# A change to a kernel

A Trainium2 kernel in raw Bass. Each change is traced through the code before it is run; then its result is given, and at the end why.

## The inputs

From the reference program:

~~~python
kernel_name = 'mk_lm_tower_d2_tok_ids512_r4_52d6c5'
~~~

The reference program's inputs, by name, type and shape:

~~~text
x: int32 [4, 1024]
mask_BS_i1_0: int32 [4, 1024]
L0_tok_tok_emb: float32 [8000, 128]
L0_tok_pos_emb: float32 [1024, 128]
L0_tok_Wq: float32 [2, 128, 128]
L0_tok_Wk: float32 [2, 128, 128]
L0_tok_Wv: float32 [2, 128, 128]
L0_tok_Wo: float32 [2, 128, 128]
L0_tok_bo: float32 [2, 128]
L0_tok_ln1_g: float32 [2, 128]
L0_tok_ln1_b: float32 [2, 128]
L0_tok_ln2_g: float32 [2, 128]
L0_tok_ln2_b: float32 [2, 128]
L0_tok_W1: float32 [2, 128, 512]
L0_tok_b1: float32 [2, 512]
L0_tok_W2: float32 [2, 512, 128]
L0_tok_b2: float32 [2, 128]
L0_attn_gamma: float32 [128]
L0_attn_beta: float32 [128]
L0_attn_w_xyz: float32 [128, 384]
L0_attn_b_xyz: float32 [384]
L0_attn_w_end: float32 [128, 128]
L0_attn_b_end: float32 [128]
L0_ffn_Wr: float32 [8, 128]
L0_ffn_W1: float32 [8, 512, 128]
L0_ffn_W2: float32 [8, 128, 512]
L1_attn_Wq: float32 [128, 128]
L1_attn_Wk: float32 [128, 64]
L1_attn_Wv: float32 [128, 64]
L1_ffn_gate_w: float32 [128, 16]
L1_ffn_gate_b: float32 [16]
L1_ffn_shared_w1: float32 [128, 192]
L1_ffn_shared_b1: float32 [192]
L1_ffn_shared_w2: float32 [96, 128]
L1_ffn_shared_b2: float32 [128]
L1_ffn_shared_act: float32 [5]
L1_ffn_expert_w1: float32 [16, 128, 192]
L1_ffn_expert_b1: float32 [16, 192]
L1_ffn_expert_w2: float32 [16, 96, 128]
L1_ffn_expert_b2: float32 [16, 128]
L1_ffn_expert_act: float32 [16, 5]
~~~

## The kernel

This version passes the check below. Parts that the changes do not touch are left out, as marked.

~~~python
from contextlib import ExitStack
import numpy as np
import concourse.bass as bass
from concourse import mybir
F32 = mybir.dt.float32
BF16 = mybir.dt.bfloat16
F32R = mybir.dt.float32r
I32 = mybir.dt.int32
ALU = mybir.AluOpType
ACT = mybir.ActivationFunctionType
AX_X = mybir.AxisListType.X
P = 128
B, T = 4, 1024
N = B * T
CH = 512
NCH = N // CH
H, HD = 8, 16
U = B * H
VOCAB = 8000
LAYERS = 2
FF = 512
FB = FF // P
# ... lines 23 to 52 left out
    before = dict(calls=0, mx=0, red=0, sc=0, items=0, qk=0, chain=0, init=0, oev=0, stores=0, z=0, rest_v=0, rest_p=0, rest_n=0)
# ... lines 54 to 91 left out
def at(n, step=1):
    return (n + CREDIT) * step
def build(nc, A):
    with ExitStack() as ctx:
# ... lines 96 to 111 left out
        z_scr = [scratch(f"z_scr{x}", (U, HD, T)) for x in range(4)]
        g0_scr = scratch("g0_scr", (N // P, E0, P))
        g1_scr = scratch("g1_scr", (N // P, E1, P))
        xT = sb("xT", [P, N])
# ... lines 116 to 139 left out
        w_e1 = sb("w_e1", [P, E0, FF])
        w_e2 = sb("w_e2", [P, E0, FB, P])
# ... lines 142 to 147 left out
            def take(shape, dt=F32, parts=P):
                n = int(np.prod(shape))
                words = n if dt in (F32, I32) else (n + 1) // 2
                v = work[0:parts, used[0]:used[0] + words]
                used[0] += words
                assert used[0] <= WORK, used[0]
                if dt != F32:
                    v = v.bitcast(dt)
                if len(shape) == 2:
                    v = v.rearrange("p (a b) -> p a b", a=shape[0])
                if len(shape) == 3:
                    v = v.rearrange("p (a b c) -> p a b c", a=shape[0], b=shape[1])
                return v
            return take
        bank = ctx.enter_context(nc.psum_tensor("bank", [P, 8, CH], F32))
        s_const = sem("const_ready")
        s_w = sem("weights_in")
        s_wl = sem("layer_weights_in")
# ... lines 166 to 168 left out
        s_settled = sem("settled")
# ... lines 170 to 173 left out
        def settled(eng):
            eng.sem_inc(s_settled, 1)
# ... lines 176 to 190 left out
        take = area()
# ... lines 192 to 205 left out
        def em_sp(sp):
            sp.dma_start(em_tok, A["x"].rearrange("b (t p) -> (b t) p", p=P)).then_inc(EM["tok"], 16)
            sp.dma_start(em_pos, A["pos"].rearrange("(t p) d -> p t d", p=P)).then_inc(EM["pos"], 16)
            sp.dma_start(em_mi, A["mask"].partition_broadcast(P)).then_inc(EM["mask"], 16)
        def em_sp_mask(sp):
# ... lines 211 to 215 left out
            sp.wait_ge(EM["mask_out"], at(B * H, 16))
        def em_pool(pool):
            pool.wait_ge(EM["idx"], at(1))
            def body(b, p):
                settled(pool)
                pool.tensor_copy(em_cur[p], em_idx[:, bass.ds(b * TB, TB)]).then_inc(EM["cur"], 1)
                pool.wait_ge(EM["cur"], at(b + 1))
                settled(pool)
                for t in range(TB):
                    g, n = t % 4, b * TB + t
                    pool.wait_ge(EM["posed"], at(n + 1 - 4))
                    settled(pool)
                    pool.indirect_dma_start(out=em_row[g], out_offset=None, in_=A["tok"],
                                            in_offset=bass.IndirectOffsetOnAxis(ap=em_cur[p][:, t:t + 1], axis=0),
# ... lines 230 to 241 left out
        def em_dve(v):
# ... lines 243 to 245 left out
            v.tensor_scalar(em_neg, em_f, 0.0, float(VOCAB), ALU.is_lt, ALU.mult).then_inc(EM["idx_f"], 1)
            v.wait_ge(EM["idx_f"], at(2))
            v.tensor_tensor(em_f, em_f, em_neg, ALU.add).then_inc(EM["idx_f"], 1)
# ... lines 249 to 254 left out
            for b in range(B):
# ... lines 256 to 258 left out
            for b in range(B):
                for x in range(3):
                    v.tensor_scalar(em_mr[b][0:1, x, :], mask_f[0:1, b, :], -MASK_PARTS[x], MASK_PARTS[x],
                                    ALU.mult, ALU.add).then_inc(EM["mask_rows"], 1)
            v.wait_ge(EM["pos"], at(1, 16))
            def body(b, p):
                for t in range(TB):
# ... lines 266 to 268 left out
                    v.tensor_tensor(em_sum[g], em_row[g], em_pos[:, t, :], ALU.add).then_inc(EM["posed"], 1)
            em_batches(v, body)
        def em_act(act):
            def body(b, p):
                for t in range(TB):
                    g, n = t % 4, b * TB + t
                    act.wait_ge(EM["turned"], at(n + 1))
                    act.activation(xT[:, bass.ds(n * P, P)], bank[:, g, 0:P], ACT.Copy).then_inc(EM["copied"], 1)
            em_batches(act, body)
        take = area()
# ... lines 279 to 283 left out
        LN_NAMES = ["mean", "cent", "sq", "var", "log", "rstd", "vr", "vrr", "newton", "raw", "norm", "done"]
        def ln_pe(pe, S, base, src):
            for c in range(NCH):
                if c >= 4:
                    pe.wait_ge(S["cent"], at(base + c + 1 - 4))
                pe.matmul(bank[:, c % 4, :], mean_w[:, :], src[:, c * CH:(c + 1) * CH],
                          start=True, stop=True).then_inc(S["mean"], 1)
            for c in range(NCH):
                pe.wait_ge(S["sq"], at(base + c + 1))
                if c >= 4:
                    pe.wait_ge(S["vr"], at(base + c + 1 - 4))
                pe.matmul(bank[:, 4 + c % 4, :], mean_w[:, :], ln_sq[:, c % 4, :],
                          start=True, stop=True).then_inc(S["var"], 1)
        def ln_pool(pool, S, base):
            for c in range(NCH):
                t = ln_t[:, c, :]
                pool.wait_ge(S["vr"], at(base + c + 1))
                pool.tensor_tensor(t, t, ln_r[:, c, :], ALU.mult).then_inc(S["vrr"], 1)
                pool.wait_ge(S["vrr"], at(base + c + 1))
                settled(pool)
                pool.tensor_scalar(t, t, -0.5, 1.5, ALU.mult, ALU.add).then_inc(S["newton"], 1)
        def ln_dve(v, S, base, src, gained=False):
            def norm(c):
                v.wait_ge(S["newton"], at(base + c + 1))
                v.wait_ge(S["raw"], at(base + c + 1))
                out = ln_n[:, c, :] if gained else hT[:, c * CH:(c + 1) * CH]
                v.tensor_tensor(out, ln_n[:, c, :], ln_t[:, c, :], ALU.mult).then_inc(S["norm"], 1)
            for c in range(NCH):
                v.wait_ge(S["mean"], at(base + c + 1))
                v.tensor_tensor(ln_c[:, c, :], src[:, c * CH:(c + 1) * CH], bank[:, c % 4, :],
                                ALU.subtract).then_inc(S["cent"], 1)
            for c in range(NCH):
                v.wait_ge(S["rstd"], at(base + c + 1))
                v.scalar_tensor_tensor(out=ln_t[:, c, :], in0=bank[:, 4 + c % 4, :], scalar=EPS,
                                       in1=ln_r[:, c, :], op0=ALU.add, op1=ALU.mult).then_inc(S["vr"], 1)
                v.tensor_tensor(ln_n[:, c, :], ln_c[:, c, :], ln_r[:, c, :], ALU.mult).then_inc(S["raw"], 1)
# ... lines 320 to 326 stand in the diff
                               bias=gain[1], scale=gain[0]).then_inc(S["done"], 1)
            settled(act)
            act.preload_act_table_set("natural_log_exp_and_others")
            for c in range(NCH):
                act.wait_ge(S["cent"], at(base + c + 1))
                if c >= 4:
                    act.wait_ge(S["var"], at(base + c + 1 - 4))
                act.activation(ln_sq[:, c % 4, :], ln_c[:, c, :], ACT.Square).then_inc(S["sq"], 1)
            for c in range(NCH):
                act.wait_ge(S["var"], at(base + c + 1))
                act.activation(ln_r[:, c, :], bank[:, 4 + c % 4, :], ACT.Ln,
# ... lines 338 to 343 stand in the diff
                for c in range(NCH - 3, NCH):
                    apply(c)
        def qkv_buffers(g):
            take = area()
            r = dict()
# ... lines 349 to 353 left out
            r["v"] = [take([H, 12, HD]) for _ in range(2)]
# ... lines 355 to 359 left out
        QK_NAMES = ["h", "h_used", "mm", "evac", "two", "q", "chain", "pads"]
# ... lines 361 to 366 left out
        def batch_no(g, l, b):
            return (g["before"]["calls"] + l) * B + b
        def pairs(eng, body):
            with eng.Fori(0, B // 2 - 1) as i:
                for p in range(2):
                    body(i, p, True)
            for p in range(2):
                body(B // 2 - 1, p, p == 0)
        def wait_stored(eng, S, l, g, i, p):
            eng.wait_ge(S[f"stored{p}"], at(g["before"]["stores"] + (l * (B // 2) + i) * g["stores"], 16))
        def qkv_pool(pool, S, l, g):
            R = QB[g["mode"]]
            def prepare(i, p):
# ... lines 380 to 382 left out
                settled(pool)
                main = pool.tensor_scalar(R["h"][:, p, g["pad"]:g["pad"] + T], hT[:, bass.ds(b * T, T)], 1.0,
                                          None, ALU.mult)
# ... lines 386 to 389 left out
                pool.tensor_copy(R["h"][:, p, 0:g["pad"]],
                                 hT[:, bass.ds(b * T, 1)].broadcast_to([P, g["pad"]])).then_inc(S["h"], 1)
                pool.tensor_copy(R["h"][:, p, g["pad"] + T:g["nk"]],
                                 hT[:, bass.ds(b * T + T - 1, 1)].broadcast_to([P, g["nk"] - g["pad"] - T])
                                 ).then_inc(S["h"], 1)
            def body(i, p, more):
                if more:
                    prepare(i + p, 1 - p)
                for n, (kind, c, w) in enumerate(qkv_items(g)[:n_qk(g)]):
                    parts = R["qp" if kind == "q" else "kp"][p]
                    c0 = c + (g["pad"] if kind == "k" else 0)
                    pool.wait_ge(S["two"], at(g["before"]["qk"] + (l * B + 2 * i + p) * n_qk(g) + n + 1))
                    pool.tensor_tensor(parts[:, 2, c0:c0 + w], R["f"][:, n % 3, 0:w], parts[:, 1, c0:c0 + w],
# ... lines 403 to 405 left out
        def qkv_pe(pe, S, l, g, wq, wk, wv, wq2=None, wk2=None, bv=None):
            R = QB[g["mode"]]
            items = qkv_items(g)
            def body(i, p, more):
                b = 2 * i + p
                for n, (kind, c, w) in enumerate(items):
                    s = 2 * (n % 3)
                    m = g["before"]["items"] + (l * B + b) * len(items) + n
# ... lines 414 to 416 left out
                    if kind == "v":
                        for t in range(4):
                            hs = R["h"][:, p, (c + t) * g["qt"]:(c + t) * g["qt"] + P]
                            last = pe.matmul(bank[:, s, t * P:(t + 1) * P], hs, wv,
                                             start=True, stop=bv is None)
                            if bv is not None:
                                last = pe.matmul(bank[:, s, t * P:(t + 1) * P], ones_row[:, :], bv,
                                                 start=False, stop=True)
                    else:
                        x = hT[:, bass.ds(b * T + c, w)]
                        last = pe.matmul(bank[:, s, 0:w], wq if kind == "q" else wk, x,
                                         start=True, stop=True)
                        if wq2 is not None:
                            last = pe.matmul(bank[:, s + 1, 0:w], wq2 if kind == "q" else wk2,
                                             x, start=True, stop=True)
                    last.then_inc(S["mm"], 1)
                pe.wait_ge(S["mm"], at(m + 1))
                pe.sem_inc(S["h_used"], 1)
            pairs(pe, body)
        def qkv_act(act, S, l, g, bq=0.0, bk=0.0):
            R = QB[g["mode"]]
            items = qkv_items(g)
            def body(i, p, more):
                b = 2 * i + p
                for n, (kind, c, w) in enumerate(items):
                    s = n % 3
                    m = g["before"]["items"] + (l * B + b) * len(items) + n
                    act.wait_ge(S["mm"], at(m + 1))
# ... lines 445 to 450 left out
                    else:
                        act.wait_ge(S["q"], at(g["before"]["qk"] + (l * B + b) * n_qk(g) + (n + 1 - 3 if n >= 3 else 0)))
# ... lines 453 to 458 left out
        def qkv_dve(v, S, l, g):
# ... lines 460 to 467 left out
            def body(i, p, more):
                b = 2 * i + p
                count = [0]
                base = g["before"]["chain"] + (l * B + b) * g["links"]
                def link(ins):
                    ins.then_inc(S["chain"], 1)
                    count[0] += 1
                    v.wait_ge(S["chain"], at(base + count[0]))
                wait_stored(v, S, l, g, i, p)
                for n, (kind, c, w) in enumerate(items[:n_qk(g)]):
                    s = n % 3
                    f = R["f"][:, s, 0:w]
                    parts = R["qp" if kind == "q" else "kp"][p]
                    c0 = c + (g["pad"] if kind == "k" else 0)
                    v.wait_ge(S["evac"], at(g["before"]["items"] + (l * B + b) * len(items) + n + 1))
# ... lines 483 to 493 left out
                    v.tensor_copy(parts[:, 1, c0:c0 + w], f).then_inc(S["two"], 1)
            pairs(v, body)
        def qkv_sp(sp, S, l, g):
            R = QB[g["mode"]]
            items = qkv_items(g)
            if g["mode"] == "causal":
                sp.dma_start(R["cos"], A["cos"].rearrange("a p t -> p a t")).then_inc(S["rope"], 16)
                sp.dma_start(R["sin"], A["sin"].rearrange("a p t -> p a t")).then_inc(S["rope"], 16)
# ... lines 502 to 519 left out
            for p in range(2):
                wait_stored(sp, S, l, g, B // 2, p)
# ... lines 522 to 552 left out
        def scrambled(scr):
            return scr.rearrange("u d t -> u (d t)").rearrange("u (s h r) -> u s h r", s=8, h=HD)
# ... lines 555 to 584 left out
        def attn_sp(sp, S, l, g):
            R = AB[g["mode"]]
            def load(i, j, start=False):
                u, s = g["slots"] * i + j, slot_sem(S, "load", j)
                rows = g["score_rows"]
# ... lines 590 to 593 left out
                sp.dma_start(R["q"][0:STACK, j, :],
                             q_stack[bass.ds(u, 1), :, 0:g["nq"]].rearrange("u r t -> (u r) t")).then_inc(s, 16)
                sp.dma_start(R["k"][0:rows, j, :],
                             k_stack[bass.ds(u, 1), 0:rows, 0:g["nk"]].rearrange("u r t -> (u r) t")).then_inc(s, 16)
                sp.dma_start(R["vc"][:, j, :, :].rearrange("p t d -> p (t d)"),
                             v_flat[bass.ds(u, 1), :, 0:g["nt"] * HD].rearrange("u p x -> (u p) x")).then_inc(s, 16)
# ... lines 600 to 605 left out
            def store(i, j):
                u, s = g["slots"] * i + j, slot_sem(S, "z", j)
                sp.wait_ge(S["oev"], at(g["before"]["oev"] + (l * U + u + 1) * g["evacs"]))
                for x in g["z_parts"]:
# ... lines 610 to 613 left out
                    else:
                        sp.dma_start(z_scr[x][bass.ds(u, 1), :, :].rearrange("u d t -> (u d) t"), z).then_inc(s, 16)
# ... lines 616 to 637 left out
        def attn_pool(pool, S, l, g):
# ... lines 639 to 649 left out
            def values(i, j, fresh=False):
# ... lines 651 to 667 left out
                link(2, pool.tensor_tensor(R["vt"], v, vb[:, :, 0:HD], ALU.subtract))
                link(3, pool.tensor_copy(vb[:, :, HD:2 * HD], R["vt"]))
                link(4, pool.tensor_tensor(vb[:, :, 2 * HD:3 * HD], R["vt"], vb[:, :, HD:2 * HD], ALU.subtract))
                link(5, pool.tensor_copy(vr[:, :, 0:HD], vb[:, :, 0:HD]))
                pool.tensor_copy(vr[:, :, HD:2 * HD], R["vt"]).then_inc(S["vpad"], 1)
# ... lines 673 to 819 left out
        def attn_act(act, S, l, g):
            R = AB[g["mode"]]
            ring = 3 if g["mode"] == "window" else 4
            settled(act)
            act.preload_act_table(ACT.Exp)
            def exp(i, j, t):
# ... lines 826 to 835 left out
                act.activation(o, x, ACT.Exp, scale=SCALE).then_inc(S["exp"], 1)
# ... lines 837 to 861 left out
        def attn_dve(v, S, l, g):
# ... lines 863 to 884 left out
            def split(i, j):
# ... lines 886 to 889 left out
                if g["late"]:
                    v.tensor_scalar(rest, mt, -1.0, None, ALU.mult).then_inc(S["red"], 1)
                    return
                part = [R["ap"][0:g["nt"], j % 4, x, 0:g["qt"]] for x in range(3)]
                v.tensor_scalar(part[0], mt, -1.0, None, ALU.mult).then_inc(S["chain"], 1)
                v.wait_ge(S["chain"], at(3 * u + 1))
                v.scalar_tensor_tensor(out=rest, in0=mt, scalar=-1.0, in1=part[0], op0=ALU.mult,
# ... lines 897 to 920 left out
            for j in range(2):
                for s in range(len(MS)):
                    maximum(0, j, s)
                if j == 0 or not g["late"]:
                    split(0, j)
# ... lines 926 to 1000 stand in the diff
                                           op1=ALU.add).then_inc(S["x"], 1)
# ... lines 1002 to 1020 stand in the diff
        def ffn_pe(pe, S, l):
            def up(c, g):
                for k in range(FB):
                    pe.wait_ge(S["act"], at((l * NCH + c) * FB + k + 1 - 4))
                    pe.matmul(bank[:, k, :], w_tok1[:, k * P:(k + 1) * P], hT[:, bass.ds(c * CH, CH)],
                              start=True, stop=True).then_inc(S["up"], 1)
# ... lines 1027 to 1034 left out
            with pe.Fori(0, NCH // 2 - 1) as i:
# ... lines 1036 to 1042 left out
        def ffn_act(act, S, l):
            with act.Fori(0, NCH // 2) as i:
# ... lines 1045 to 1051 left out
        def ffn_dve(v, S, l):
            with v.Fori(0, NCH // 2) as i:
                for g in range(2):
                    v.wait_ge(S["down"], at(l * NCH + 2 * i + g + 1))
                    x = xT[:, bass.ds((2 * i + g) * CH, CH)]
                    v.scalar_tensor_tensor(out=x, in0=bank[:, 4 + g, :], scalar=vec_tok[:, 5:6], in1=x,
                                           op0=ALU.add, op1=ALU.add).then_inc(S["x"], 1)
        NT_ = N // P
        take = area()
# ... lines 1061 to 1064 left out
        GA_NAMES = ["mm", "lg", "turn", "tok", "chain", "shift", "exp", "gates", "rows", "copied"]
# ... lines 1066 to 1068 left out
        def gate_pe(pe, S, E, wr):
            with pe.Fori(0, NCH // 2) as i:
                for g in range(2):
                    n = 2 * i + g
                    pe.wait_ge(S["lg"], at(n + 1 - 2))
                    pe.matmul(bank[0:E, g, :], wr, hT[:, bass.ds(n * CH, CH)], start=True, stop=True
                              ).then_inc(S["mm"], 1)
                    pe.wait_ge(S["lg"], at(n + 1))
                    pe.wait_ge(S["tok"], at(n + 1 - 2))
                    settled(pe)
# ... lines 1079 to 1085 left out
            last.then_inc(S["rows"], 1)
        def gate_act(act, S, E, bias):
            with act.Fori(0, NCH // 2) as i:
                for g in range(2):
                    n = 2 * i + g
                    act.wait_ge(S["mm"], at(n + 1))
# ... lines 1092 to 1095 left out
            act.activation(key, key, ACT.Exp).then_inc(S["exp"], 1)
        def gate_dve(v, S, E):
# ... lines 1098 to 1105 left out
            def pick(one, source, top):
                link(v.tensor_reduce(top, source, AX_X, ALU.max))
                link(v.tensor_tensor(key, source, wide(top), ALU.is_equal))
                link(v.tensor_tensor(key, key, order, ALU.mult))
# ... lines 1110 to 1113 left out
            with v.Fori(0, NCH // 2) as i:
                for g in range(2):
                    n = 2 * i + g
                    v.wait_ge(S["turn"], at(n + 1))
                    v.tensor_copy(ga_buf[0][:, bass.ds(n * 4 * E, 4 * E)], bank[:, 2 + g, 0:4 * E]
# ... lines 1119 to 1121 left out
            link(v.tensor_scalar(w, first, -1.0, 1.0, ALU.mult, ALU.add))
            link(v.tensor_tensor(w, w, lt, ALU.mult))
# ... lines 1124 to 1132 left out
            v.tensor_tensor(w, key, wide(ga_m[3]), ALU.mult).then_inc(S["gates"], 1)
            v.wait_ge(S["rows"], at(1))
# ... lines 1135 to 1142 left out
        take = area()
# ... lines 1144 to 1191 left out
        def moe_dve(v, S):
            with v.Fori(0, NCH) as c:
                for e in range(E0):
# ... lines 1195 to 1198 left out
                    v.tensor_tensor(mo_t[:, e % 2, :], bank[:, 4 + e % 2, :], mo_g[:, e % 4, :],
                                    ALU.mult).then_inc(S["t"], 1)
                    v.wait_ge(S["t"], at(n + 1))
                    x = xT[:, bass.ds(c * CH, CH)]
                    v.tensor_tensor(x, x, mo_t[:, e % 2, :], ALU.add).then_inc(S["x"], 1)
# ... lines 1204 to 1207 left out
        take = area()
# ... lines 1209 to 1226 left out
        def rows(k):
# ... lines 1228 to 1249 left out
        def swi_sp(sp, S):
            for dst, src in ((sw_wg, A["sw1g"]), (sw_wu, A["sw1u"]), (sw_w2, A["sw2"]), (sw_p, A["sact"]),
                             (sw_eb[0:E2], A["sb2"])):
                sp.dma_start(dst, src).then_inc(S["w"], 16)
            sp.wait_ge(S["ones"], at(1))
            with sp.Fori(0, NCH) as c:
                sp.wait_ge(S["down"], at(c * KB))
                sp.dma_start(sw_cw[0:E1, :].rearrange("e (t q) -> e t q", t=4),
                             g1_scr[bass.ds(c * 4, 4), :, :].rearrange("t e q -> e t q")).then_inc(S["cw"], 16)
# ... lines 1259 to 1264 left out
        def swi_pool(pool, S):
            pool.memset(sw_cw[0:E2, :], 1.0).then_inc(S["ones"], 1)
            with pool.Fori(0, NCH) as c:
                for k in range(GB):
# ... lines 1269 to 1271 left out
                    pool.tensor_tensor(sw_u[:, k % 4, :], sw_u[:, k % 4, :], sw_g[:, k % 4, :],
                                       ALU.mult).then_inc(S["u"], 1)
        def swi_pe(pe, S):
            def hidden(c, k):
                m = rows(k)
                for x, (w, done, read) in enumerate(((sw_wg, S["hg"], S["gt"]), (sw_wu, S["hu"], S["ut"]))):
                    pe.wait_ge(read, over(c, k, 3))
                    pe.matmul(bank[0:m, 3 * x + k % 3, :], w[:, k * P:k * P + m],
                              hT[:, bass.ds(c * CH, CH)], start=True, stop=True).then_inc(done, 1)
# ... lines 1281 to 1301 left out
        def swi_act(act, S):
            act.wait_ge(S["prep"], at(1))
            act.activation(sw_c, sw_c, ACT.Exp, scale=-1.0).then_inc(S["prep"], 1)
            act.wait_ge(S["prep"], at(2))
            act.activation(sw_c, sw_c, ACT.Ln, bias=one_t[:, 0:1]).then_inc(S["prep"], 1)
# ... lines 1307 to 1315 left out
            def chunk(c, more):
                for k in range(KB):
# ... lines 1318 to 1324 left out
                    act.activation(sw_sg[0:m, slot(k, 2), :], sw_gg[0:m, slot(k, 4), :], ACT.Sigmoid,
                                   scale=sw_p[0:m, 2, k:k + 1]).then_inc(S["sg"], 1)
# ... lines 1327 to 1332 left out
        def swi_dve(v, S):
            raw = sw_p[:, 5:7, :]
# ... lines 1335 to 1338 left out
            v.scalar_tensor_tensor(out=sw_c, in0=raw, scalar=0.0, in1=sw_c, op0=ALU.max,
                                   op1=ALU.add).then_inc(S["prep"], 1)
            v.wait_ge(S["prep"], at(4))
            v.tensor_scalar(sw_n, sw_c, -1.0, None, ALU.mult).then_inc(S["prep"], 1)
            for x, part in enumerate((sw_n[:, 1, :], sw_c[:, 1, :], sw_p[:, 1, :])):
                v.wait_ge(S["prep"], at(5 + x))
                v.tensor_tensor(part, part, sw_p[:, 4, :], ALU.add).then_inc(S["prep"], 1)
            v.wait_ge(S["prep"], at(8))
            def clip(c, k):
                n, m = c * KB + k, rows(k)
# ... lines 1349 to 1356 left out
            def product(c, k):
                n, m = c * KB + k, rows(k)
                v.wait_ge(S["sg"], at(n + 1))
                v.scalar_tensor_tensor(out=sw_t[0:m, k % 2, :], in0=sw_sg[0:m, slot(k, 2), :],
                                       scalar=sw_p[0:m, 3, k:k + 1], in1=sw_gg[0:m, slot(k, 4), :],
                                       op0=ALU.mult, op1=ALU.mult).then_inc(S["t"], 1)
# ... lines 1363 to 1366 left out
                v.tensor_tensor(sw_o[0:m, k % 3, :], sw_t[0:m, k % 2, :], sw_u[0:m, slot(k, 4), :],
                                ALU.mult).then_inc(S["o"], 1)
            def chunk(c, more):
# ... lines 1370 to 1376 left out
                x = xT[:, bass.ds(c * CH, CH)]
                v.tensor_tensor(x, x, bank[:, 6, :], ALU.add).then_inc(S["x"], 1)
            clip(0, 0)
            clip(0, 1)
            with v.Fori(0, NCH - 1) as c:
                chunk(c, True)
            chunk(NCH - 1, False)
        take = area()
# ... lines 1385 to 1387 left out
        def fin_dve(v):
            with v.Fori(0, NCH // 2) as i:
                for g in range(2):
                    v.wait_ge(FI["turned"], at(2 * i + g + 1 - 2))
                    v.tensor_copy(fi_s[:, g, :], xT[:, bass.ds((2 * i + g) * CH, CH)]).then_inc(FI["staged"], 1)
        def fin_pe(pe):
            with pe.Fori(0, NCH // 2) as i:
# ... lines 1395 to 1400 left out
        def fin_act(act):
            with act.Fori(0, NCH // 2) as i:
# ... lines 1403 to 1406 left out
        def fin_sp(sp):
            with sp.Fori(0, NCH // 2) as i:
                for g in range(2):
                    sp.wait_ge(FI["copied"], at(2 * i + g + 1))
                    sp.dma_start(A["out"][bass.ds((2 * i + g) * CH, CH), :].rearrange("(t q) d -> q t d", q=P),
# ... lines 1412 to 1416 left out
        LN = sems("ln", LN_NAMES)
        QKV = sems("qkv", QK_NAMES, QK_DMA)
        AT = sems("attn", AT_NAMES, AT_DMA)
        OU = sems("out", OU_NAMES, OU_DMA)
# ... lines 1421 to 1428 left out
        def vt(i):
            return vec_tok[:, i:i + 1]
# ... lines 1431 to 1439 left out
        def _(sp):
            started(sp, 1)
            em_sp(sp)
            for dst, src in ((w_a0, A["a0_w"]), (vec_a0, A["a0_v"]), (bv_a0, A["a0_bv"]), (w_a1, A["a1_w"]),
                             (wr0, A["wr0"]), (wr1, A["wr1"]), (br1, A["br1"])):
# ... lines 1445 to 1452 stand in the diff
                    shape = "o p a b -> (o p) a b" if len(dst.shape) == 3 else "o p a -> (o p) a"
                    s = src[bass.ds(l, 1)]
                    sp.dma_start(dst[:], s.rearrange(shape)).then_inc(s_wl, 16)
                phase_end(sp, "ln1", l)
                qkv_sp(sp, QKV, l, win)
# ... lines 1458 to 1460 left out
                out_sp(sp, OU, l, parts=False)
                phase_end(sp, "out", l)
                phase_end(sp, "ln2", l)
                phase_end(sp, "ffn", l)
            phase_end(sp, "ln3")
            phase_end(sp, "res")
# ... lines 1467 to 1472 stand in the diff
            phase_end(sp, "out0")
            phase_end(sp, "ln5")
            gate_sp(sp, G0, E0, g0_scr)
            phase_end(sp, "gate0")
            moe_sp(sp, MO)
# ... lines 1478 to 1483 left out
            out_sp(sp, OU, LAYERS + 1, scramble=True)
# ... lines 1485 to 1492 left out
        def _(pool):
# ... lines 1494 to 1507 left out
            def keep(m, pattern, base, mult):
                return pool.affine_select(out=m, in_=m, compare_op=ALU.is_ge, fill=OUTSIDE, base=base,
                                          pattern=pattern, channel_multiplier=mult)
# ... lines 1511 to 1516 left out
            link(pool.affine_select(out=ident[:, :], in_=ident[:, :], compare_op=ALU.not_equal, fill=1.0,
                                    base=0, pattern=[[-1, P]], channel_multiplier=1))
            link(pool.affine_select(out=identb[:, :], in_=identb[:, :], compare_op=ALU.not_equal, fill=1.0,
                                    base=0, pattern=[[-1, P]], channel_multiplier=1))
            pool.sem_inc(s_const, 1)
            em_pool(pool)
            for j in range(SLOTS):
                for x in (2, 3):
                    pool.tensor_scalar(vr_all[:, j, :, x * HD:(x + 1) * HD],
                                       mean_w[:, :].rearrange("p (t d) -> p t d", d=HD), 0.0, float(x - 2),
                                       ALU.mult, ALU.add)
# ... lines 1528 to 1534 left out
            with pool.Fori(0, LAYERS) as l:
                ln_pool(pool, LN, l * (2 * NCH))
# ... lines 1537 to 1541 left out
                out_pool(pool, OU, l, parts=False)
                phase_end(pool, "out", l)
                ln_pool(pool, LN, l * (2 * NCH) + NCH)
                phase_end(pool, "ln2", l)
                phase_end(pool, "ffn", l)
            ln_pool(pool, LN, ln_at(4))
            phase_end(pool, "ln3")
            phase_end(pool, "res")
            ln_pool(pool, LN, ln_at(5))
# ... lines 1551 to 1555 left out
            out_pool(pool, OU, LAYERS)
            phase_end(pool, "out0")
            ln_pool(pool, LN, ln_at(6))
# ... lines 1559 to 1561 left out
            ln_pool(pool, LN, ln_at(7))
# ... lines 1563 to 1567 left out
            out_pool(pool, OU, LAYERS + 1)
            phase_end(pool, "out1")
            ln_pool(pool, LN, ln_at(8))
            phase_end(pool, "ln7")
            phase_end(pool, "gate1")
            swi_pool(pool, SW)
            phase_end(pool, "swi")
        @block.tensor
        def _(pe):
            started(pe, 2)
            pe.wait_ge(s_const, 2)
# ... lines 1579 to 1586 stand in the diff
                phase_end(pe, "qkv", l)
                attn_pe(pe, AT, l, win)
                phase_end(pe, "attn", l)
                out_pe(pe, OU, l, w_tok[:, 3, :])
                phase_end(pe, "out", l)
                ln_pe(pe, LN, l * (2 * NCH) + NCH, xT)
# ... lines 1593 to 1599 stand in the diff
            ln_pe(pe, LN, ln_at(5), hT)
            phase_end(pe, "ln4")
            qkv_pe(pe, QKV, 0, full, w_a0[:, 0, :], w_a0[:, 1, :], w_a0[:, 2, :], bv=bv_a0[:, :])
            phase_end(pe, "qkv0")
            attn_pe(pe, AT, 0, full)
            phase_end(pe, "attn0")
            out_pe(pe, OU, LAYERS, w_a0[:, 3, :])
            phase_end(pe, "out0")
            ln_pe(pe, LN, ln_at(6), xT)
# ... lines 1609 to 1614 stand in the diff
            phase_end(pe, "ln6")
            qkv_pe(pe, QKV, 0, causal, w_a1[:, 0, :], w_a1[:, 2, :], w_a1[:, 4, :],
                   wq2=w_a1[:, 1, :], wk2=w_a1[:, 3, :])
            phase_end(pe, "qkv1")
            attn_pe(pe, AT, 0, causal)
            phase_end(pe, "attn1")
            phase_end(pe, "out1")
            ln_pe(pe, LN, ln_at(8), xT)
# ... lines 1623 to 1629 left out
        def _(v):
# ... lines 1631 to 1633 left out
            with v.Fori(0, LAYERS) as l:
                ln_dve(v, LN, l * (2 * NCH), xT, gained=True)
                phase_end(v, "ln1", l)
                qkv_dve(v, QKV, l, win)
                phase_end(v, "qkv", l)
                attn_dve(v, AT, l, win)
                phase_end(v, "attn", l)
                out_dve(v, OU, l, vt(4), parts=False)
                phase_end(v, "out", l)
                ln_dve(v, LN, l * (2 * NCH) + NCH, xT, gained=True)
                phase_end(v, "ln2", l)
                ffn_dve(v, FT, l)
                phase_end(v, "ffn", l)
            v.wait_ge(s_w, 16 * 9)
            ln_dve(v, LN, ln_at(4), xT)
            phase_end(v, "ln3")
            with v.Fori(0, NCH) as c:
                x = xT[:, bass.ds(c * CH, CH)]
                v.tensor_tensor(x, x, hT[:, bass.ds(c * CH, CH)], ALU.add).then_inc(RE["x"], 1)
            v.wait_ge(RE["x"], at(NCH))
            phase_end(v, "res")
            ln_dve(v, LN, ln_at(5), hT, gained=True)
# ... lines 1656 to 1660 left out
            out_dve(v, OU, LAYERS, va(4))
            phase_end(v, "out0")
            ln_dve(v, LN, ln_at(6), xT)
# ... lines 1664 to 1668 left out
            ln_dve(v, LN, ln_at(7), xT)
# ... lines 1670 to 1674 left out
            out_dve(v, OU, LAYERS + 1, None, project=False)
            phase_end(v, "out1")
            ln_dve(v, LN, ln_at(8), xT)
# ... lines 1678 to 1682 left out
            fin_dve(v)
        @block.scalar
        def _(act):
            started(act, 4)
            em_act(act)
# ... lines 1688 to 1694 stand in the diff
                attn_act(act, AT, l, win)
                phase_end(act, "attn", l)
                out_act(act, OU, l, parts=False)
                phase_end(act, "out", l)
                ln_act(act, LN, l * (2 * NCH) + NCH, (vt(2), vt(3)))
                phase_end(act, "ln2", l)
                ffn_act(act, FT, l)
                phase_end(act, "ffn", l)
            act.wait_ge(s_w, 16 * 9)
            ln_act(act, LN, ln_at(4), None)
            phase_end(act, "ln3")
            phase_end(act, "res")
            ln_act(act, LN, ln_at(5), (va(0), va(1)))
            phase_end(act, "ln4")
            qkv_act(act, QKV, 0, full, bq=va(2), bk=va(3))
            phase_end(act, "qkv0")
            attn_act(act, AT, 0, full)
            phase_end(act, "attn0")
            out_act(act, OU, LAYERS)
            phase_end(act, "out0")
            ln_act(act, LN, ln_at(6), None)
# ... lines 1716 to 1720 left out
            ln_act(act, LN, ln_at(7), None)
# ... lines 1722 to 1726 left out
            out_act(act, OU, LAYERS + 1)
            phase_end(act, "out1")
            ln_act(act, LN, ln_at(8), None)
# ... lines 1730 to 1747 left out
def kernel(**inputs):
# ... lines 1749 to 1754 left out
    def blocks(rows):
        short = -len(rows) % P
        rows = np.concatenate([rows, np.zeros((short, rows.shape[1]), rows.dtype)])
        return rows.reshape(-1, P, rows.shape[1]).transpose(1, 0, 2)
# ... lines 1759 to 1761 left out
    twice = np.concatenate([np.arange(HD) + HD * (h // 2) for h in range(H)])
    twice_swap = np.concatenate([(np.arange(HD) ^ 1) + HD * (h // 2) for h in range(H)])
# ... lines 1764 to 1771 left out
    arrays = {
# ... lines 1773 to 1775 left out
        "tok_w2": x[t + "W2"].reshape(LAYERS, FB, P, P).transpose(0, 2, 1, 3),
        "tok_v": pack(x[t + "ln1_g"], x[t + "ln1_b"], x[t + "ln2_g"], x[t + "ln2_b"], x[t + "bo"], x[t + "b2"]),
        "tok_b1": x[t + "b1"].reshape(LAYERS, FB, P).transpose(0, 2, 1),
# ... lines 1779 to 1785 left out
        "e1": x[f + "W1"].transpose(2, 0, 1),
        "e2": x[f + "W2"].reshape(E0, P, FB, P).transpose(3, 0, 2, 1),
# ... lines 1788 to 1803 left out
    return r.results[0]["out"].reshape(B, T, P)
~~~

## The check

Each version is built for the chip and then run in the instruction-level simulator with its race detector on. The run must end, and the outputs must be finite and agree with the reference within bounds. A version can fail by a data race, a semaphore race, a deadlock, NaN or inf, wrong values, a read of memory that it has not written, or a refusal by the build. The simulator fills memory that was never written with NaN and refuses most reads of bytes that still belong to an earlier tile.

## Change 1, to the kernel above

~~~diff
--- before.py
+++ after.py
@@ -320,7 +320,7 @@
                 if c:
                     norm(c - 1)
             norm(NCH - 1)
-        def ln_act(act, S, base, gain):
+        def ln_act(act, S, base, gain, weights=None):
             def apply(c):
                 act.wait_ge(S["norm"], at(base + c + 1))
                 act.activation(hT[:, c * CH:(c + 1) * CH], ln_n[:, c, :], ACT.Identity,
@@ -338,6 +338,9 @@
                                bias=eps_t[:, 0:1]).then_inc(S["log"], 1)
                 act.wait_ge(S["log"], at(base + c + 1))
                 act.activation(ln_r[:, c, :], ln_r[:, c, :], ACT.Exp, scale=-0.5).then_inc(S["rstd"], 1)
+                if c == 3 and weights is not None:
+                    act.wait_ge(s_wl, weights)
+                    settled(act)
                 if gain is not None and c >= 3:
                     apply(c - 3)
             if gain is not None:
@@ -926,75 +929,80 @@
             rest_of(0, 0, 0)
             rest_of(0, 0, 1)
             walk(v, g, body)
+        OR = 4
         take = area()
-        ou_n = take([2, CH])
-        ou_n1 = take([2, CH])
-        ou_n2 = take([2, CH])
-        ou_d = take([2, CH])
-        ou_z = take([2, CH])
-        ou_r = take([2, CH])
-        ou_t = take([2, CH])
+        ou_n = take([OR, CH])
+        ou_n1 = take([OR, CH])
+        ou_n2 = take([OR, CH])
+        ou_d = take([OR, CH])
+        ou_z = take([OR, CH])
+        ou_r = take([OR, CH])
+        ou_t = take([OR, CH])
         OU_NAMES = ["n1", "n2", "log", "rec", "dr", "newton", "raw", "z", "mm", "x"]
-        OU_DMA = ["in0", "in1"]
-        def out_loads(l, b, parts):
-            if parts:
-                return 2 * LAYERS * B + 4 * ((l - LAYERS) * B + b)
-            return 2 * (l * B + b)
+        OU_DMA = ["in0", "in1", "in2", "in3"]
+        def out_in(S, l, c, parts):
+            uses = NCH // OR
+            before = 2 * uses * (LAYERS if parts else l) + (4 * uses * (l - LAYERS) if parts else 0)
+            return S[f"in{c % OR}"], at(before + (4 if parts else 2) * (c // OR + 1), 16)
         def out_sp(sp, S, l, scramble=False, parts=True):
-            with sp.Fori(0, B) as b:
-                for g in range(2):
-                    n = l * NCH + 2 * b + g
-                    sp.wait_ge(S["z"], at(n + 1 - 2))
-                    for buf, src in ((ou_d, z_scr[3]), (ou_n, z_scr[0]), (ou_n1, z_scr[1]), (ou_n2, z_scr[2]))[
-                            0:4 if parts else 2]:
-                        if scramble:
-                            rows = scrambled(src).rearrange("u s h r -> u (s h) r").rearrange(
-                                "(b k m) p r -> b m p k r", k=H // 2, m=2)
-                            sp.dma_start(buf[:, g, :].rearrange("p (k r) -> p k r", r=P),
-                                         rows[bass.ds(b, 1), g, :, :, :].rearrange("b p k r -> (b p) k r")
-                                         ).then_inc(S["in0"] if g == 0 else S["in1"], 16)
-                            continue
-                        sp.dma_start(buf[:, g, :], src[bass.ds(b * H, H), :, g * CH:(g + 1) * CH].rearrange(
-                            "u d t -> (u d) t")).then_inc(S["in0"] if g == 0 else S["in1"], 16)
+            for c in range(NCH):
+                b, g, s = c // 2, c % 2, S[f"in{c % OR}"]
+                if c >= OR:
+                    sp.wait_ge(S["z"], at(l * NCH + c + 1 - OR))
+                for buf, src in ((ou_d, z_scr[3]), (ou_n, z_scr[0]), (ou_n1, z_scr[1]), (ou_n2, z_scr[2]))[
+                        0:4 if parts else 2]:
+                    if scramble:
+                        rows = scrambled(src).rearrange("u s h r -> u (s h) r").rearrange(
+                            "(b k m) p r -> b m p k r", k=H // 2, m=2)
+                        sp.dma_start(buf[:, c % OR, :].rearrange("p (k r) -> p k r", r=P), rows[b, g, :, :, :]
+                                     ).then_inc(s, 16)
+                    else:
+                        sp.dma_start(buf[:, c % OR, :], src[b * H:(b + 1) * H, :, g * CH:(g + 1) * CH].rearrange(
+                            "u d t -> (u d) t")).then_inc(s, 16)
         def out_act(act, S, l, parts=True):
             settled(act)
             act.preload_act_table_set("natural_log_exp_and_others")
-            with act.Fori(0, B) as b:
-                for g in range(2):
-                    n = l * NCH + 2 * b + g
-                    act.wait_ge(S["in0"] if g == 0 else S["in1"], at(out_loads(l, b + 1, parts), 16))
-                    act.wait_ge(S["z"], at(n + 1 - 2))
-                    act.activation(ou_r[:, g, :], ou_d[:, g, :], ACT.Ln).then_inc(S["log"], 1)
-                    act.wait_ge(S["log"], at(n + 1))
-                    act.activation(ou_r[:, g, :], ou_r[:, g, :], ACT.Exp, scale=-1.0).then_inc(S["rec"], 1)
+            for c in range(NCH):
+                n, g = l * NCH + c, c % OR
+                act.wait_ge(*out_in(S, l, c, parts))
+                if c >= OR:
+                    act.wait_ge(S["z"], at(n + 1 - OR))
+                act.activation(ou_r[:, g, :], ou_d[:, g, :], ACT.Ln).then_inc(S["log"], 1)
+                act.wait_ge(S["log"], at(n + 1))
+                act.activation(ou_r[:, g, :], ou_r[:, g, :], ACT.Exp, scale=-1.0).then_inc(S["rec"], 1)
         def out_pool(pool, S, l, parts=True):
-            with pool.Fori(0, B) as b:
-                for g in range(2):
-                    n = l * NCH + 2 * b + g
-                    if parts:
-                        pool.wait_ge(S["in0"] if g == 0 else S["in1"], at(out_loads(l, b + 1, parts), 16))
-                        pool.tensor_tensor(ou_n[:, g, :], ou_n[:, g, :], ou_n1[:, g, :], ALU.add).then_inc(S["n1"], 1)
-                    pool.wait_ge(S["rec"], at(n + 1))
-                    pool.wait_ge(S["z"], at(n + 1 - 2))
-                    pool.tensor_tensor(ou_t[:, g, :], ou_d[:, g, :], ou_r[:, g, :], ALU.mult).then_inc(S["dr"], 1)
-                    pool.wait_ge(S["dr"], at(n + 1))
-                    settled(pool)
-                    pool.tensor_scalar(ou_t[:, g, :], ou_t[:, g, :], -1.0, 2.0, ALU.mult, ALU.add
-                                       ).then_inc(S["newton"], 1)
+            for c in range(NCH):
+                n, g = l * NCH + c, c % OR
+                if parts:
+                    pool.wait_ge(*out_in(S, l, c, parts))
+                    pool.tensor_tensor(ou_n[:, g, :], ou_n[:, g, :], ou_n1[:, g, :], ALU.add).then_inc(S["n1"], 1)
+                pool.wait_ge(S["rec"], at(n + 1))
+                if c >= OR:
+                    pool.wait_ge(S["z"], at(n + 1 - OR))
+                pool.tensor_tensor(ou_t[:, g, :], ou_d[:, g, :], ou_r[:, g, :], ALU.mult).then_inc(S["dr"], 1)
+                pool.wait_ge(S["dr"], at(n + 1))
+                settled(pool)
+                pool.tensor_scalar(ou_t[:, g, :], ou_t[:, g, :], -1.0, 2.0, ALU.mult, ALU.add
+                                   ).then_inc(S["newton"], 1)
         def out_dve(v, S, l, bias, project=True, parts=True):
-            def z(n, g):
+            def raw(c):
+                n, g = l * NCH + c, c % OR
                 if parts:
                     v.wait_ge(S["n1"], at(n + 1 - LAYERS * NCH))
                     v.tensor_tensor(ou_n[:, g, :], ou_n[:, g, :], ou_n2[:, g, :], ALU.add).then_inc(S["n2"], 1)
                     v.wait_ge(S["n2"], at(n + 1 - LAYERS * NCH))
                 v.wait_ge(S["rec"], at(n + 1))
-                v.wait_ge(S["mm"], at(n + 1 - 2))
+                if c >= OR:
+                    v.wait_ge(S["mm"], at(n + 1 - OR))
                 v.tensor_tensor(ou_z[:, g, :], ou_n[:, g, :], ou_r[:, g, :], ALU.mult).then_inc(S["raw"], 1)
+            def z(c):
+                n, g = l * NCH + c, c % OR
                 v.wait_ge(S["raw"], at(n + 1))
                 v.wait_ge(S["newton"], at(n + 1))
                 v.tensor_tensor(ou_z[:, g, :], ou_z[:, g, :], ou_t[:, g, :], ALU.mult).then_inc(S["z"], 1)
-            def add(n, g, c):
-                x = xT[:, bass.ds(c * CH, CH)]
+            def add(c):
+                n, g = l * NCH + c, c % OR
+                x = xT[:, c * CH:(c + 1) * CH]
                 if project:
                     v.wait_ge(S["mm"], at(n + 1))
                     v.scalar_tensor_tensor(out=x, in0=bank[:, g, :], scalar=bias, in1=x, op0=ALU.add,
@@ -1002,19 +1010,20 @@
                 else:
                     v.wait_ge(S["z"], at(n + 1))
                     v.tensor_tensor(x, x, ou_z[:, g, :], ALU.add).then_inc(S["mm"], 1)
-            with v.Fori(0, B) as b:
-                n = l * NCH + 2 * b
-                z(n, 0)
-                z(n + 1, 1)
-                add(n, 0, 2 * b)
-                add(n + 1, 1, 2 * b + 1)
+            for c in range(NCH + 3):
+                if c >= 3:
+                    add(c - 3)
+                if c < NCH:
+                    raw(c)
+                if 1 <= c <= NCH:
+                    z(c - 1)
         def out_pe(pe, S, l, wo):
-            with pe.Fori(0, B) as b:
-                for g in range(2):
-                    n = l * NCH + 2 * b + g
-                    pe.wait_ge(S["z"], at(n + 1))
-                    pe.wait_ge(S["x"], at(n + 1 - 2))
-                    pe.matmul(bank[:, g, :], wo, ou_z[:, g, :], start=True, stop=True).then_inc(S["mm"], 1)
+            for c in range(NCH):
+                n, g = l * NCH + c, c % OR
+                pe.wait_ge(S["z"], at(n + 1))
+                if c >= OR:
+                    pe.wait_ge(S["x"], at(n + 1 - OR))
+                pe.matmul(bank[:, g, :], wo, ou_z[:, g, :], start=True, stop=True).then_inc(S["mm"], 1)
         take = area()
         ff_r = take([2, FB, CH])
         FF_NAMES = ["up", "act", "down", "x"]
@@ -1445,8 +1454,6 @@
                 sp.dma_start(dst[:], src).then_inc(s_w, 16)
             em_sp_mask(sp)
             phase_end(sp, "em")
-            for dst, src in ((w_e1, A["e1"]), (w_e2, A["e2"])):
-                sp.dma_start(dst[:], src).then_inc(s_w, 16)
             with sp.Fori(0, LAYERS) as l:
                 for dst, src in ((w_tok, A["tok_w"]), (w_tok1, A["tok_w1"]), (w_tok2, A["tok_w2"]),
                                  (vec_tok, A["tok_v"]), (b1_tok, A["tok_b1"])):
@@ -1467,6 +1474,8 @@
             phase_end(sp, "ln4")
             qkv_sp(sp, QKV, 0, full)
             phase_end(sp, "qkv0")
+            for dst, src in ((w_e1, A["e1"]), (w_e2, A["e2"])):
+                sp.dma_start(dst[:], src).then_inc(s_w, 16)
             attn_sp(sp, AT, 0, full)
             phase_end(sp, "attn0")
             out_sp(sp, OU, LAYERS)
@@ -1579,8 +1588,6 @@
             em_pe(pe)
             phase_end(pe, "em")
             with pe.Fori(0, LAYERS) as l:
-                pe.wait_ge(s_wl, (l + 1) * 5 * 16)
-                settled(pe)
                 ln_pe(pe, LN, l * (2 * NCH), xT)
                 phase_end(pe, "ln1", l)
                 qkv_pe(pe, QKV, l, win, w_tok[:, 0, :], w_tok[:, 1, :], w_tok[:, 2, :])
@@ -1593,7 +1600,7 @@
                 phase_end(pe, "ln2", l)
                 ffn_pe(pe, FT, l)
                 phase_end(pe, "ffn", l)
-            pe.wait_ge(s_w, 16 * 9)
+            pe.wait_ge(s_w, 16 * 7)
             ln_pe(pe, LN, ln_at(4), xT)
             phase_end(pe, "ln3")
             phase_end(pe, "res")
@@ -1609,6 +1616,7 @@
             phase_end(pe, "ln5")
             gate_pe(pe, G0, E0, wr0[:, :])
             phase_end(pe, "gate0")
+            pe.wait_ge(s_w, 16 * 9)
             moe_pe(pe, MO)
             phase_end(pe, "moe")
             ln_pe(pe, LN, ln_at(7), xT)
@@ -1688,7 +1696,7 @@
             phase_end(act, "em")
             with act.Fori(0, LAYERS) as l:
                 act.wait_ge(s_wl, (l + 1) * 5 * 16)
-                ln_act(act, LN, l * (2 * NCH), (vt(0), vt(1)))
+                ln_act(act, LN, l * (2 * NCH), (vt(0), vt(1)), weights=(l + 1) * 5 * 16)
                 phase_end(act, "ln1", l)
                 qkv_act(act, QKV, l, win)
                 phase_end(act, "qkv", l)
~~~

### Trace

1. The hunks in order.
 - `ln_act` gains `weights=None`; at `c == 3` ACT waits on `s_wl` and calls `settled(act)`.
 - The out phase goes from 2 to `OR = 4` slots. `ou_n` to `ou_t` become `[4, CH]`, `in2`/`in3` are added, `out_in` replaces `out_loads`, the loops become Python loops over `c`, and PSUM banks 0-3 replace 0-1.
 - `out_dve` is split into `raw`, `z` and `add`, staggered; `out_pe` is unrolled.
 - SP: the loads of `w_e1` and `w_e2` (each `s_w` +16) leave the spot after `em` and go after `phase_end(sp, "qkv0")`.
 - PE: the per-layer `s_wl` wait and `settled(pe)` go; `s_w` at ln3 drops from `16 * 9` to `16 * 7`; `16 * 9` is waited before `moe_pe`.
 - ACT: the first `ln_act` of each layer passes `weights=(l + 1) * 5 * 16`.

2. `ln_act` and the removed PE wait. Could PE read `w_tok` before it lands? Five DMAs per layer raise `s_wl` by 80; ACT waits for 80 at l=0 and 160 at l=1, in full multiples. ACT keeps its own `act.wait_ge(s_wl, (l + 1) * 5 * 16)` ahead of `ln_act`, and only later does `apply` write hT. PE's ln1 matmuls use `mean_w` and `src`, not the layer weights. Its first use of `w_tok` is in `qkv_pe`, which also needs hT, written by ACT after that wait; `phase_end(pe, "ln1", l)` stands between. The body of `phase_end` is left out, but the passing kernel already needs some order from ACT's hT writes to PE's reads at this point. One `settled` leaves PE and one enters ACT per layer, so the number of increments of `s_settled` is unchanged.

3. Space for the out area. Seven tiles of 4 x 512 words make 14336 words. The ln buffers `ln_c`, `ln_r`, `ln_t`, `ln_n` are indexed by c up to 7 with 512 columns, so 4 x 8 x 512 = 16384 words, in an area bounded by the same `WORK`. The new area is smaller than one that already builds.

4. Counts in `out_in`. `uses` = 8 // 4 = 2. At l=0 without parts, c=0 gives `at(2, 16)` on `in0` and c=4 gives `at(4, 16)`. Two DMAs per chunk reach 2 and 4. At l=1 `before` = 4, so the targets are 6 and 8. With parts and l=2, `before` = 8, targets 12 and 16; at l=3 `before` = 16, targets 20 and 24. Four DMAs per chunk agree. Could the second round's DMAs fill the first round's count? SP issues c=4 after `sp.wait_ge(S["z"], at(l * NCH + 1))`, and z(0) needs newton(0) and raw(0). These need `rec`, which ACT produces only after waiting the full `in0` target, so increments of two rounds do not mix. With parts the pool also waits the target before n1.

5. Slot reuse. SP overwrites `ou_d` slot 0 at c=4 after z(0). Readers of the old bytes are ACT's Ln (before rec) and the pool's dr (before newton); z(0) waits newton. The DVE read of `ou_n` is raw(0), awaited by z(0) on `raw`. ACT rewrites `ou_r` after z(n-4), and the pool rewrites `ou_t` after z(n-4). `raw` rewrites `ou_z` after mm(n-4), the matmul that read it. Every reuse has its line.

6. `out_dve` order by hand. c=0: raw(0). c=1: raw(1), z(0). c=2: raw(2), z(1). c=3: add(0), raw(3), z(2). c=4: add(1), raw(4), z(3); raw(4) waits mm 1, which add(0) already needed. c=8: add(5), z(7). c=10: add(7). Could add(c-3) block on something DVE issues later? It needs mm(c-3), from a PE matmul after z(c-3), which was issued in trip c-2. PE at c=4 waits x for n=0, from add(0) in trip 3. No cycle there. With `project=False`, `add` itself raises mm: add(0) in trip 3 precedes raw(4) in trip 4. In PSUM, PE writes bank 4 % 4 = 0 again only after add(0) has read it.

7. Scrambled SP loads: `rows[b, g, :, :, :]` drops two static axes and leaves p, k, r against a destination viewed as p, k, r. Partition stays the leading dim on the SBUF side.

8. The moved `s_w` loads. Before the change SP issues seven loads (`w_a0`, `vec_a0`, `bv_a0`, `w_a1`, `wr0`, `wr1`, `br1`), 112 in all, then two more after `em`, giving 144. Now 144 is reachable only after SP passes `phase_end(sp, "qkv0")`. Which engines wait for 144 earlier? PE was lowered to `16 * 7`. DVE, after the layer loop, still has `v.wait_ge(s_w, 16 * 9)` directly before `ln_dve(v, LN, ln_at(4), xT)`. ACT still has `act.wait_ge(s_w, 16 * 9)` directly before `ln_act(act, LN, ln_at(4), None)`. No hunk touches either line. Their counts carry no `at`, so no credit applies: both stop at 112 of 144.

9. Can SP nevertheless reach the moved loads while DVE and ACT stand still? Between ln3 and there SP must pass `phase_end` for ln3, res and ln4, then `qkv_sp(sp, QKV, 0, full)` and `phase_end` for qkv0. Part of `qkv_sp` is left out, but its end shows `wait_stored(sp, S, l, g, B // 2, p)`, a wait for stores of the q, k and v parts. The q and k parts come from DVE (`parts[:, 1, c0:c0 + w]` after `evac`) and from the pool after DVE's `two`. Stores of that data must wait on engines that are now behind ln3, and the kernel before the change, race-free, has to carry such waits.

10. The other engines at that point. PE issues ln3's mean matmuls for c=0..3 and at c=4 waits `cent`, which only DVE raises. The pool's `ln_pool` waits `vr`, again from DVE. So DVE and ACT wait for two loads that SP issues after qkv0; SP waits for qkv0 data that needs DVE and ACT. The cycle closes on every schedule.

11. The remaining wait, `pe.wait_ge(s_w, 16 * 9)` before `moe_pe`, would sit correctly after the moved loads, but it is never reached.

12. Weighing. The out-phase rewrite and the weight wait close line by line, and they run earlier, in layers 0 and 1, without a fault in the printed lines. The certain fault is the stale `16 * 9` on DVE and ACT before ln3: only 112 can arrive. The forecast is a deadlock at the start of ln3, after the two layers have run.

Verdict before the run: it deadlocks (chance of passing: 3 in 100).

### Result

The version deadlocked.

~~~text
DeadlockException: Deadlock detected!
simulate(): machine quiescent with 38 timeline(s) still parked — deadlock:
  Core 0: DVE waits for SP, SP waits for PL, PL waits for DVE.
  The program has branches, so an instruction said to be still to come may never run.
  Core 0: DVE is stuck at I-11781 (EventSemaphore, just before kernel.py:313): weights_in (Sem101) is 112 and must be >= 144. SP I-1042 (DMACopy, kernel.py:1478) wo
~~~

## Trying a fix

Step 8 found this: DVE's `v.wait_ge(s_w, 16 * 9)` is I-11781, with `weights_in` at 112 of 144; SP I-1042 is a moved load, and the message is cut there. ACT's identical wait is the same slip. Both need `16 * 7`, keeping the loads where the change put them.

~~~diff
--- before.py
+++ after.py
@@ -1653,5 +1653,5 @@
                 ffn_dve(v, FT, l)
                 phase_end(v, "ffn", l)
-            v.wait_ge(s_w, 16 * 9)
+            v.wait_ge(s_w, 16 * 7)
             ln_dve(v, LN, ln_at(4), xT)
             phase_end(v, "ln3")
@@ -1709,5 +1709,5 @@
                 ffn_act(act, FT, l)
                 phase_end(act, "ffn", l)
-            act.wait_ge(s_w, 16 * 9)
+            act.wait_ge(s_w, 16 * 7)
             ln_act(act, LN, ln_at(4), None)
             phase_end(act, "ln3")
~~~

Seven loads supply 112 before ln3, and they cover the vectors that DVE and ACT read later. Only PE reads `w_e1` and `w_e2`, behind its own wait for 144. The two later increments are likely ordered after all three waits through the phase ends. The risk is a left-out wait for 144, or a fault in the causal or scrambled out phases that this deadlock hid. Chance of passing: 86 in 100.

The patched version passed the check.

The run confirms that 112 suffices on DVE and ACT; the two lowered waits were not tested apart, and the patched version was not run on a chip. The patch cures the fault and gives up nothing of the change. The forecast's "Only PE reads `w_e1` and `w_e2`" guesses at left-out lines, `moe_pe` among them. Another place to mend is SP: issuing both loads before its `phase_end(sp, "ln3")` would meet 144 on DVE and ACT, but give up their late spot. PE's wait for `16 * 7` before ln3 could then go back to `16 * 9`: nothing printed orders the two increments after that wait.

## Why change 1 failed

A wait for a count is met only if enough increments can arrive without anything that the waiting engine does after the wait. That rule comes from the code and the message. Before the change, SP issued all nine loads ahead of its layer loop, so 144 was reachable without any progress past ln3. A chip would hang too: the Trainium skill's page on debugging hangs lists an unsatisfiable set of semaphore waits as a cause.

The trace in hindsight. Steps 8 to 10 decided it, and they hold. Step 9 rested partly on left-out lines of `qkv_sp`, and step 2 on the unseen body of `phase_end`; the message confirms that SP is held, through the pool. The patched version keeps the whole change and adds two lowered counts, so the check accepts what steps 2 to 7 argued: the moved weight wait, the four-slot counts, slot reuse, the `add`/`raw` order and the scrambled loads. It also passes with the `moe_pe` wait of step 11.

To carry over. When DMAs that raise a shared semaphore are moved later, list every engine's wait on that semaphore and check that each count between the old and new spot is reachable without the moved loads, or that the issuing engine can reach the moved loads without anything that a waiter does after its wait.
